# A change to a kernel

A Trainium2 kernel in raw Bass. Each change is traced through the code before it is run; then its result is given, and at the end why.

## The inputs

From the reference program:

~~~python
kernel_name = 'mk_perceiver_d2_seqx_r4_42bd12'
~~~

The reference program's inputs, by name, type and shape:

~~~text
x: float32 [1, 128, 256]
ctx_1024: float32 [1, 12544, 256]
mask_SxS_bc0: bool [128, 128]
L0_xattn_Wq: float32 [256, 256]
L0_xattn_Wk: float32 [256, 256]
L0_xattn_Wv: float32 [256, 256]
L0_xattn_hist_W: float32 [256, 512]
L0_xattn_hist_b: float32 [512]
L0_xattn_hist_ln_g: float32 [512]
L0_xattn_hist_ln_b: float32 [512]
L0_xattn_ctx_W1: float32 [512, 128]
L0_xattn_ctx_b1: float32 [128]
L0_xattn_ctx_W2: float32 [128, 1]
L0_xattn_ctx_b2: float32 [1]
L0_xattn_kg_W1: float32 [512, 256]
L0_xattn_kg_b1: float32 [256]
L0_xattn_kg_ln_g: float32 [256]
L0_xattn_kg_ln_b: float32 [256]
L0_xattn_kg_W2: float32 [256, 144]
L0_xattn_kg_b2: float32 [144]
L0_xattn_proj_W: float32 [256, 256]
L0_xattn_proj_b: float32 [256]
L0_attn_Wh: float32 [256, 256]
L0_attn_bh: float32 [256]
L0_attn_Wq: float32 [256, 256]
L0_attn_bq: float32 [256]
L0_attn_Wk: float32 [256, 256]
L0_attn_bk: float32 [256]
L0_attn_Wv: float32 [256, 256]
L0_attn_bv: float32 [256]
L0_attn_beta: float32 [256]
L0_attn_ln_w: float32 [256]
L0_attn_ln_b: float32 [256]
L0_attn_Wo: float32 [256, 256]
L0_attn_bo: float32 [256]
L0_ffn_Wg: float32 [16, 256]
L0_ffn_We_gate: float32 [16, 128, 256]
L0_ffn_We_up: float32 [16, 128, 256]
L0_ffn_We_down: float32 [16, 256, 128]
L0_ffn_Ws_gate: float32 [512, 256]
L0_ffn_Ws_up: float32 [512, 256]
L0_ffn_Ws_down: float32 [256, 512]
L0_ffn_Wsg: float32 [1, 256]
L1_xattn_Wq: float32 [256, 256]
L1_xattn_bq: float32 [256]
L1_xattn_Wo: float32 [256, 256]
L1_xattn_bo: float32 [256]
L1_attn_w_qkvff: float32 [1280, 256]
L1_attn_w_gated: float32 [256, 256]
L1_attn_b_gated: float32 [256]
L1_attn_w_proj: float32 [256, 256]
L1_attn_b_proj: float32 [256]
L1_attn_gn_w: float32 [256]
L1_attn_gn_b: float32 [256]
L1_attn_w_ff: float32 [256, 512]
L1_attn_rms_w: float32 [256]
L1_ffn_U1: float32 [256, 64]
L1_ffn_V1: float32 [64, 1024]
L1_ffn_b1: float32 [1024]
L1_ffn_U2: float32 [1024, 64]
L1_ffn_V2: float32 [64, 256]
L1_ffn_b2: float32 [256]
~~~

## The kernel

This version passes the check below. Parts that the changes do not touch are left out, as marked.

~~~python
from contextlib import ExitStack
import numpy as np
import concourse.bass as bass
from concourse import mybir
F32 = mybir.dt.float32
F32R = mybir.dt.float32r
U8 = mybir.dt.uint8
U32 = mybir.dt.uint32
ALU = mybir.AluOpType
ACT = mybir.ActivationFunctionType
AX_X = mybir.AxisListType.X
P = 128
T = 128
D = 256
KD = D // P
H = 16
HD = D // H
S = 12544
# ... lines 19 to 21 left out
CH = 256
NCH = S // CH
HB = CH // 2
PW = 2 * CH
NP = -(-NCH // 2)
GC = 8
GP = GC // 2
GW = GC * CH
# ... lines 30 to 35 stand in the diff
SUM_AT, MAX_COL, N_STAT = 2 * CT, 2 * CT + 1, 2 * CT + 2
QH = 4
QUARTERS = H // QH
BAND_ROWS = 2 * T
ROW_TOKENS = D // HD
NG = H // 2
VW = HD + 1
TILES = S // P
UT = 4
UK = UT * P
EU = -(-TILES // UT)
# ... lines 47 to 50 left out
LEAD = 3
NPB = 6
VT = 8
VG = -(-TILES // VT)
# ... lines 55 to 63 left out
        self.sem, self.names, self.at = sem, names.split(), 0
    def done(self, ins, name):
        assert self.names[self.at] == name, (self.names[self.at], name)
        self.at += 1
        ins.then_inc(self.sem, 1)
    def wait(self, eng, name):
        eng.wait_ge(self.sem, self.names.index(name) + 1)
def wait_at(eng, sem, value):
    if isinstance(value, int) and value <= 0:
        return
    eng.wait_ge(sem, value)
# ... lines 75 to 90 left out
def step_plan():
    steps, placed, turned = [], EU + LEAD, 1
# ... lines 93 to 102 left out
    at, out = 0, {}
    for name, width in parts:
# ... lines 105 to 113 left out
ACT_STEPS = """
g_w xT1 kT0 v0 kg_h kern_e
# ... lines 116 to 122 stand in the diff
probT2 probT3 o0 o0T x1 var2 xn2 xT2 v1
kv_blocks var_att gated1 gT x2 var3 xn3 xT3 g_neg hid0 hid1 mixed0 hid2 mixed1 hid3 mixed2 hid4 mixed3 x3 var4
xn4 xT4 q4_parts q_max q_stack o1 o1T x5 var5 xn5 xT5 ss5 xr xrT rot k_blocks5 scoreT0 scoreT1 scoreT2
scoreT3 gn_var y5n yT x5b var6 xn6 xT6 pT qT2 x6"""
CONST_COLS, N_CONST = pack_columns([
    ("ident", P), ("same_head", P), ("flip", P), ("sel_high", 4 * P), ("sel_low", 4 * P),
    ("iota", E)])
HIST_COLS, N_HIST = pack_columns([
# ... lines 131 to 142 left out
FFN_PIECES = 4
FFN_PIECE = N_FFN // FFN_PIECES
XW_COLS, N_XW = pack_columns([("x_w", KD * D), ("x_b", KD)])
# ... lines 146 to 154 left out
        at, width = CONST_COLS[name]
# ... lines 156 to 190 left out
def build_kernel(nc, k_scratch, v_scratch, ones_scratch, band_scratch, ctx_t, x_in, mask_in, mask_flip_in, const_in, hist_in, l0_in, rows0_in, xw_in, x_bo_in, x_o_in, l1_in, rows1_in, v_in,
                 tables_in, out):
    with ExitStack() as outer:
        def sem(name):
            return outer.enter_context(nc.semaphore(name))
        def sb(name, shape, dt=F32, scope=outer):
            return scope.enter_context(nc.sbuf_tensor(name, shape, dt))
        bank = outer.enter_context(nc.psum_tensor("bank", [P, 8, 512], F32))
# ... lines 199 to 203 left out
        ones = sb("ones", [P, 1])
        half_power = sb("half_power", [P, 2])
# ... lines 206 to 209 left out
        x_wts = sb("x_wts", [P, N_XW])
        zeros = sb("zeros", [P, H * BAND_ROWS * 3 // P])
        def part(tile, cols, name, k=None):
            at, width = cols[name]
            view = tile[:, at:at + width]
            return view if k is None else view.rearrange("p (k n) -> p k n", k=k)
        ident = part(const, CONST_COLS, "ident")
# ... lines 217 to 241 left out
        w2_wide = sb("w2_wide", [P, P], scope=la)
# ... lines 243 to 245 left out
        square = sb("square", [P, CT, CH], scope=la)
# ... lines 247 to 253 left out
        hidden = sb("hidden", [P, PW], scope=la)
        logits = sb("logits", [P, 2, GW], scope=la)
        pair_max = sb("pair_max", [P, 2, GP], scope=la)
        x_high = sb("x_high", [P, KD, D], F32R, scope=la)
# ... lines 258 to 264 stand in the diff
        hw_W = sb("hw_W", [P, KD * C2], scope=raw)
# ... lines 266 to 270 left out
        rows0 = sb("rows0", [1, N_ROWS0], scope=ab)
# ... lines 272 to 277 left out
        bands = sb("bands", [P, H, T, 3], scope=lb)
# ... lines 279 to 283 left out
        kern = sb("kern", [P, H, 9], scope=lb)
# ... lines 285 to 291 left out
        k_sig = sb("k_sig", [P, D], scope=lc)
# ... lines 293 to 298 left out
        att1 = sb("att1", [P, D], scope=lc)
        gT = sb("gT", [P, KD, T], scope=lc)
# ... lines 301 to 316 left out
        le = ExitStack()
# ... lines 318 to 323 left out
        neg_max = sb("neg_max", [P, 2, 32], F32R, scope=le)
        o_part = sb("o_part", [P, NG, T], scope=le)
# ... lines 326 to 338 stand in the diff
        v_w = sb("v_w", [64, N_V], scope=lh)
        rows1 = sb("rows1", [1, N_ROWS1], scope=lh)
# ... lines 341 to 346 stand in the diff
        sq = sb("sq", [P, D], scope=lf)
# ... lines 348 to 365 left out
        v_hist = {name: part(hw, HIST_COLS, name) for name in HIST_COLS}
# ... lines 367 to 374 left out
        dve_s = Steps(sem("dve_steps"), DVE_STEPS)
        act_s = Steps(sem("act_steps"), ACT_STEPS)
        pool_s = Steps(sem("pool_steps"), POOL_STEPS)
        h_loaded = [sem("h_loaded0"), sem("h_loaded1")]
        h_high, h_low, h_proj, h_sq = sem("h_high"), sem("h_low"), sem("h_proj"), sem("h_sq")
        h_add2, h_add1, h_ms, h_ve, h_rs = sem("h_add2"), sem("h_add1"), sem("h_ms"), sem("h_ve"), sem("h_rs")
        h_bc, h_rw, h_nm, h_eh = sem("h_bc"), sem("h_rw"), sem("h_nm"), sem("h_eh")
        h_w1, h_hid, h_w2, h_lg = sem("h_w1"), sem("h_hid"), sem("h_w2"), sem("h_lg")
        h_gm, h_p, h_ws = sem("h_gm"), sem("h_p"), sem("h_ws")
# ... lines 384 to 390 left out
        def pieces_of(group):
            lo, hi = GROUPS[group]
            at, width = lo % GC * CH, (hi - lo) * CH
            return [(part, c, at + part * GW // 2, min(GW // 2, width - part * GW // 2))
# ... lines 395 to 400 stand in the diff
        c_kp, c_kf, c_kh, c_kl = sem("c_kp"), sem("c_kf"), sem("c_kh"), sem("c_kl")
        c_vt, c_vc = sem("c_vt"), sem("c_vc")
        k_stored = [sem("k_stored0"), sem("k_stored1")]
        v_stored = [sem("v_stored0"), sem("v_stored1")]
        c_stack = [[sem(f"c_stack{b}{c}") for c in range(CHUNKS)] for b in range(2)]
        c_vals = [sem("c_vals0"), sem("c_vals1")]
        c_max, c_red, c_hm, c_nt = sem("c_max"), sem("c_red"), sem("c_hm"), sem("c_nt")
        c_sc, c_exp, c_wt = sem("c_sc"), sem("c_exp"), sem("c_wt")
# ... lines 409 to 414 stand in the diff
        exp_at, turn_at = {}, {}
# ... lines 416 to 423 left out
        def _(sp):
# ... lines 425 to 427 left out
            hist_src = ctx_t.rearrange("(k p) s -> p k s", p=P)
            def load_chunk(n):
                wait_at(sp, h_low, n - 1)
                sp.dma_start(hc_raw[:, n % 2], hist_src[:, :, n * CH:(n + 1) * CH]).then_inc(h_loaded[n % 2], 16)
            k_out = k_scratch.rearrange("w (m p) s -> w p m s", p=P)
            def store_keys(n):
                sp.wait_ge(c_kl, n + 1)
                cols = slice(n * CH, (n + 1) * CH)
# ... lines 436 to 453 stand in the diff
                    sp.dma_start(mask_bytes[:, 0], mask_in).then_inc(ld_mask, 16)
                    sp.dma_start(mask_bytes[:, 1], mask_flip_in).then_inc(ld_mask, 16)
                    sp.dma_start(rows_kg[:, :], rows0_in[:, 0:N_KG_ROWS]).then_inc(ld_kg, 16)
                    pool_s.wait(sp, "v_ones")
                    sp.dma_start(ones_scratch.rearrange("a (p k) -> (a p) k", k=TILES), ones_tile[:, :]).then_inc(c_ones, 16)
                    sp.dma_start(band_scratch.rearrange("h r j -> (h r j)").rearrange("(p k) -> p k", p=P),
                                 zeros[:, :]).then_inc(band_zeros, 16)
                if n % 6 == 5 and n // 6 - 1 in range(L0_PIECES):
# ... lines 462 to 486 stand in the diff
                    sp.wait_ge(c_sc, exp_at[EU * (s - 2) + ((c + 1) * CHUNK - 1) // UK][0] + 1)
                for at, which in ((0, 0), (HD, 1), (2 * HD + 1, 0)):
                    for hh in range(2):
                        row = 2 * HD * s + HD * hh
                        sp.dma_start(k_stack[s % 2][64 * hh + at:64 * hh + at + HD, cols].bitcast(F32),
                                     k_scratch[which, row:row + HD, cols]).then_inc(c_stack[s % 2][c], 16)
            def load_values(s):
                if s >= 2:
                    sp.wait_ge(c_wt, EU * (s - 1))
                sp.dma_start(vals[:, s % 2, :, 0:TILES * VW],
                             v_scratch[2 * s:2 * s + 2].rearrange("h p c -> p h c")).then_inc(c_vals[s % 2], 16)
# ... lines 498 to 500 left out
                    sp.dma_start(k_stack[b][row:row + 1, :].bitcast(F32), ones_scratch).then_inc(c_fill[b], 16)
# ... lines 502 to 510 stand in the diff
                load_keys(1, c)
# ... lines 512 to 517 left out
            sp.dma_start(x_o[:, :, :], x_o_in.rearrange("(k d) n -> d k n", d=HD)).then_inc(ld_xo, 16)
# ... lines 519 to 527 left out
        def _(pe):
            def product(out_ap, pairs):
                for n, (lhs, rhs) in enumerate(pairs):
                    last = nc.tensor.matmul(out_ap, lhs, rhs, start=(n == 0), stop=(n == len(pairs) - 1))
                return last
# ... lines 533 to 562 left out
            def weight_hidden(i, part_of):
                gb, at, width = i // GP % 2, i % GP * PW, pair_width(i)
# ... lines 565 to 567 left out
                if part_of == 0 and NP - 3 <= i < NP - 1:
                    pe.wait_ge(h_nm, CT * (NCH - 1))
                if part_of == 0 and i == NP - 1:
                    pe.wait_ge(h_hid, NP - 3)
# ... lines 572 to 576 left out
            def weight_logit(i):
# ... lines 578 to 584 stand in the diff
                wait_at(pe, c_vc, n)
                for m in range(KD):
                    cols = slice(m * P, (m + 1) * P)
                    last = product(bank[:, 7, m * CH:(m + 1) * CH],
                                   [(w[:, k, cols], v[:, b, k]) for k in range(KD)
                                    for w, v in ((x_high, hc_high), (x_low, hc_high), (x_high, hc_low))])
                last.then_inc(c_kp, 1)
            def values_turn(n):
                pe.wait_ge(c_kf, n + 1)
                for t in range(2):
                    for m in range(KD):
                        last = nc.tensor.transpose(bank[:, 7, t * D + m * P:t * D + (m + 1) * P],
                                                   k_full[:, n % 2, m, t * P:(t + 1) * P], ident)
                last.then_inc(c_vt, 1)
            dve_s.wait(pe, "x_parts")
            for n in range(NCH):
# ... lines 601 to 606 stand in the diff
                    spread_rstd(n - 1)
                if n % 2 == 1 and 0 <= (n - 7) // 2:
# ... lines 609 to 615 stand in the diff
            weight_hidden(NP - 3, 1)
            weight_logit(NP - 4)
# ... lines 618 to 628 stand in the diff
                    last = nc.tensor.transpose(bank[:, at, k * P:(k + 1) * P], src[:, k * P:(k + 1) * P], ident)
                pe_s.done(last, name_out)
            def bias(rows, cols, name, lo=0, width=None):
                at, n = cols[name]
                width = n if width is None else width
                return (ones_row[0:1, :], rows[0:1, at + lo:at + lo + width])
# ... lines 635 to 646 stand in the diff
            pe_s.done(product(bank[:, 0, 0:D], [(cc_wide[:, c], kg1[:, c]) for c in range(CT)]
                              + [bias(rows_kg, L0_ROWS, "kg_b1")]), "kg1")
# ... lines 649 to 658 left out
            for k in range(KD):
                last = nc.tensor.transpose(bank[:, 0, k * P:(k + 1) * P], kg_h[:, k * P:(k + 1) * P], ident)
            pe_s.done(last, "kg_t")
# ... lines 662 to 667 stand in the diff
                for hh in range(QH):
                    last = product(bank[:, 1 + b, hh * T:(hh + 1) * T],
# ... lines 670 to 700 left out
            dve_s.wait(pe, "o0T")
# ... lines 702 to 707 stand in the diff
            product(bank[:, 2, :], [(xT[:, k], kvh[:, k, 0:2 * D]) for k in range(KD)]
                    + [bias(rows0, L0_ROWS, "a_kvh", 0, 2 * D)])
            product(bank[:, 3, 0:D], [(xT[:, k], kvh[:, k, 2 * D:3 * D]) for k in range(KD)]
                    + [bias(rows0, L0_ROWS, "a_kvh", 2 * D, D)])
            for m in range(KD):
# ... lines 713 to 736 stand in the diff
            pe_s.done(product(bank[:, 1, 0:E + 1], [(xT[:, k], wg[:, k]) for k in range(KD)]), "gates")
            gate, up = part(wf, FFN_COLS, "gate", KD), part(wf, FFN_COLS, "up", KD)
# ... lines 739 to 750 left out
            def contract(r):
# ... lines 752 to 757 stand in the diff
                                                down[:, r * ER + n], start=True, stop=True)
# ... lines 759 to 762 left out
            pe.wait_ge(ld_ffn, 16 * FFN_PIECES)
# ... lines 764 to 923 left out
        def _(act):
            own = [0]
            def link(ins):
                own[0] += 1
                ins.then_inc(act_own, 1)
                act.wait_ge(act_own, own[0])
            A = nc.scalar.activation
            act.wait_ge(ld_hist, 32)
            act.wait_ge(ld_xw, 16)
            xb = part(x_wts, XW_COLS, "x_b")
            dve_s.wait(act, "hist_weights")
# ... lines 935 to 941 stand in the diff
                act.wait_ge(h_w1, i + 1)
                wait_at(act, h_w2, i)
                A(hidden[:, 0:width], bank[:, w1_bank(i), 0:width], ACT.Gelu, bias=v_hist["b1"]).then_inc(h_hid, 1)
            def features(i, c):
                group, at, width = i // GP, i % GP * PW, pair_width(i)
                if at % (GW // 2) == 0 and group >= 2:
                    act.wait_ge(h_ws, 2 * CT * (group - 2) + CT * (at // (GW // 2)) + c + 1)
                act.wait_ge(h_nm, CT * min(2 * i + 1, NCH - 1) + c + 1)
                A(eh[:, group % 2, c, at:at + width], normed[:, i % 2, c, 0:width], ACT.Gelu,
                  bias=v_hist["beta"][:, c:c + 1], scale=v_hist["g"][:, c:c + 1]).then_inc(h_eh, 1)
            def squares(n, half):
# ... lines 953 to 955 left out
                for c in (2 * half, 2 * half + 1):
                    ins = A(square[:, c, :], bank[:, 2 * (n % 2) + half, (c % 2) * CH:(c % 2 + 1) * CH], ACT.Square,
                            bias=b_centered[:, c:c + 1])
# ... lines 959 to 963 left out
            def weights(group):
                lo, hi = GROUPS[group]
                gb, cols = lo // GC % 2, slice(lo % GC * CH, (lo % GC + hi - lo) * CH)
# ... lines 967 to 970 left out
            def keys_full(n):
                act.wait_ge(c_kp, n + 1)
                wait_at(act, c_vt, n - 1)
                wait_at(act, c_kl, n - 1)
                for m in range(KD):
                    ins = A(k_full[:, n % 2, m, :], bank[:, 7, m * CH:(m + 1) * CH], ACT.Identity, bias=xb[:, m:m + 1])
                ins.then_inc(c_kf, 1)
            def values_copy(n):
                group, at = divmod(2 * n, VT)
                act.wait_ge(c_vt, n + 1)
                if at == 0:
                    wait_at(act, v_stored[group % 2], 16 * (group // 2))
                if n == 0:
                    pool_s.wait(act, "v_ones")
                A(vst[:, group % 2, :, at:at + 2, 0:HD].rearrange("p h t d -> p t h d"),
                  bank[:, 7, :].rearrange("p (t h d) -> p t h d", t=2, h=H), ACT.Copy).then_inc(c_vc, 1)
            high_part(0)
            high_part(1)
            def group_before(n):
                group = (n - GC - 7) // GC
# ... lines 991 to 995 left out
                    features(i, 2 * second + 1)
# ... lines 997 to 1009 stand in the diff
                    feature_pair(n - 1)
                if group_before(n) is not None:
# ... lines 1012 to 1017 stand in the diff
            feature_pair(NCH + 1)
# ... lines 1019 to 1035 stand in the diff
            act_s.done(A(v0[:, :], bank[:, 3, 0:D], ACT.Copy), "v0")
            dve_s.wait(act, "kg_n")
# ... lines 1038 to 1055 stand in the diff
            for r in range(E // ER + 1):
                pe_s.wait(act, f"expand{r}")
# ... lines 1058 to 1061 left out
            def maxima_row(s):
# ... lines 1063 to 1066 left out
                for hh in range(2):
                    row = 64 * hh + MAX_ROW
                    ins = A(q_stack[row:row + 1, s, :], bank[row:row + 1, at, 0:T], ACT.Copy)
                ins.then_inc(c_exp, 1)
            def exponentials(e):
                n, at = exp_at[e]
                width = T * len(unit_tiles(e % EU))
# ... lines 1074 to 1105 left out
        def _(pool):
# ... lines 1107 to 1116 left out
            pool_s.done(nc.gpsimd.memset(ones_tile[:, :], 1.0), "v_ones")
            def low_part(n, b):
                pool.wait_ge(h_high, n + 1)
                wait_at(pool, h_ws, n - 2 * GC)
                TT(hc_low[:, b], hc_raw[:, b], hc_high[:, b].bitcast(F32), ALU.subtract).then_inc(h_low, 1)
            def deviation(n):
                pool.wait_ge(h_ve, n + 1)
                wait_at(pool, h_bc, n)
                TT(h_rstd[:, :], h_var[:, :], half_power[:, 0:1].broadcast_to([P, 2]), ALU.pow).then_inc(h_rs, 1)
# ... lines 1126 to 1129 left out
            for m in range(NCH + 2):
                if 0 <= m - 2:
                    deviation(m - 2)
                if m < NCH:
# ... lines 1134 to 1143 stand in the diff
            power("gn_var", "gn_rstd", gn[:, 2, :], gn[:, 1, :])
            power("var6", "rstd6", rstd[:, :], var_eps[:, :])
        @block.vector
        def _(dve):
            V = nc.vector
            own = [0]
            def link(ins):
                own[0] += 1
                ins.then_inc(dve_own, 1)
                dve.wait_ge(dve_own, own[0])
            def done(ins, name):
                dve_s.done(ins, name)
                dve_s.wait(dve, name)
# ... lines 1157 to 1176 left out
            def keys_parts(n):
                b = n % 2
                dve.wait_ge(c_kf, n + 1)
                wait_at(dve, k_stored[b], 32 * (n // 2))
                V.tensor_copy(k_high[:, b], k_full[:, b]).then_inc(c_kh, 1)
                dve.wait_ge(c_kh, n + 1)
                V.tensor_tensor(k_low[:, b], k_full[:, b], k_high[:, b].bitcast(F32), ALU.subtract).then_inc(c_kl, 1)
# ... lines 1184 to 1188 left out
            def add_squares(n):
# ... lines 1190 to 1194 left out
                V.scalar_tensor_tensor(out=square1[:, :], in0=square2[:, 0, :], scalar=C2 * LN_EPS / P,
                                       in1=square2[:, 1, :], op0=ALU.add, op1=ALU.add).then_inc(h_add1, 1)
            def normalise(n, half):
                b, at = n % 2, n % 2 * CH
                dve.wait_ge(h_rw, n + 1)
                for c in (2 * half, 2 * half + 1):
                    wait_at(dve, h_eh, CT * (n // 2 - 2) + c + 1)
                    V.scalar_tensor_tensor(out=normed[:, n // 2 % 2, c, at:at + CH],
                                           in0=bank[:, 2 * b + half, (c % 2) * CH:(c % 2 + 1) * CH],
                                           scalar=b_centered[:, c:c + 1], in1=rstd_wide[:, :],
                                           op0=ALU.add, op1=ALU.mult).then_inc(h_nm, 1)
            def logit(i):
                group, at, width = group_of(i), i % GP * PW, pair_width(i)
                gb = i // GP % 2
                dve.wait_ge(h_w2, i + 1)
# ... lines 1210 to 1216 stand in the diff
                    V.tensor_reduce(group_stats[:, group, MAX_COL:MAX_COL + 1],
                                    pair_max[:, gb, pairs_of(group)[0] % GP:i % GP + 1], AX_X,
                                    ALU.max, negate=True).then_inc(h_gm, 1)
            def weighted_sum(group, half, c, lo, width):
                gb = GROUPS[group][0] // GC % 2
                dve.wait_ge(h_p, group + 1)
                part_of = eh[:, gb, c, lo:lo + width]
                V.tensor_tensor_reduce(part_of, part_of, logits[:, gb, lo:lo + width], 1.0, 0.0, ALU.mult, ALU.add,
                                       group_stats[:, group, half * CT + c:half * CT + c + 1]).then_inc(h_ws, 1)
# ... lines 1226 to 1234 left out
            def spread_x(name):
                dve.wait_ge(ld_small, 16)
                if name == "var1":
                    link(V.bn_stats(stats6[:, :], x[:, :]))
                    link(V.bn_aggr(mv[:, :], stats6[:, :]))
                    done(V.tensor_scalar(var_eps[:, :], mv[:, 1:2], LN_EPS, None, ALU.add), "var1")
                else:
# ... lines 1242 to 1249 stand in the diff
                group, piece = divmod(n - 2 * GC, GC)
                if 0 <= group:
# ... lines 1252 to 1271 left out
                weighted_sum(group, *p)
            logit(NP - 3)
# ... lines 1274 to 1280 stand in the diff
            for p in pieces_of(STEADY)[2:]:
                weighted_sum(STEADY, *p)
# ... lines 1283 to 1297 left out
            link(V.tensor_reduce(cc[:, :], g_cc[:, :, :].rearrange("p g (h c) -> p c (g h)", c=CT), AX_X, ALU.add))
# ... lines 1299 to 1306 stand in the diff
                src = x if src is None else src
# ... lines 1308 to 1310 left out
                pool_s.wait(dve, f"rstd{n}")
# ... lines 1312 to 1316 left out
            def turned(b):
                return bank[:, b, 0:D].rearrange("p (k t) -> p k t", k=KD)
            dve.wait_ge(ld_const, 16)
            def head_blocks(out, b, m, name=None):
                ins = V.tensor_tensor(out[:, m], b.unsqueeze(1).broadcast_to([P, 8, T]),
# ... lines 1322 to 1382 left out
            link(V.tensor_tensor(h_beta[:, :], bank[:, 3, 0:D], part(w0, L0_COLS, "beta"), ALU.add))
# ... lines 1384 to 1390 stand in the diff
            link(V.reciprocal(den[:, :], bank[:, 1, 0:D]))
# ... lines 1392 to 1394 left out
            link(V.tensor_tensor(att1[:, :], att1[:, :], part(w0, L0_COLS, "ln_w"), ALU.mult))
# ... lines 1396 to 1402 stand in the diff
            norm_turn(3)
# ... lines 1404 to 1489 left out
            done(V.tensor_copy(o1T[:, :].rearrange("p (b t) -> p b t", b=4), bank[0:HD, 0:4, :]), "o1T")
# ... lines 1491 to 1546 left out
def kernel(**inputs):
# ... lines 1548 to 1558 left out
    X, A, F = "L0_xattn_", "L0_attn_", "L0_ffn_"
# ... lines 1560 to 1569 left out
    rows0 = np.concatenate([a[X + "kg_b1"], a[X + "kg_b2"], a[X + "proj_b"]]
                           + [a[A + n][by_head] for n in ("bk", "bv", "bh")] + [a[A + "bo"]])[None]
# ... lines 1572 to 1594 left out
    k_scratch = nc.dram_tensor("k_scratch", (2, D, S), F32, kind="Internal").ap()
    v_scratch = nc.dram_tensor("v_scratch", (H, P, TILES * VW), F32, kind="Internal").ap()
    ones_scratch = nc.dram_tensor("ones_scratch", (1, S), F32, kind="Internal").ap()
    band_scratch = nc.dram_tensor("band_scratch", (H, BAND_ROWS, 3), F32, kind="Internal").ap()
# ... lines 1599 to 1601 left out
~~~

## The check

Each version is built for the chip and then run in the instruction-level simulator with its race detector on. The run must end, and the outputs must be finite and agree with the reference within bounds. A version can fail by a data race, a semaphore race, a deadlock, NaN or inf, wrong values, a read of memory that it has not written, or a refusal by the build. The simulator fills memory that was never written with NaN and refuses most reads of bytes that still belong to an earlier tile.

## Change 1, to the kernel above

~~~diff
--- before.py
+++ after.py
@@ -30,6 +30,10 @@
 GROUPS = [(8 * g, 8 * g + 8) for g in range(5)] + [(40, 44), (44, 48), (48, 49)]
 NGR = len(GROUPS)
 STEADY = 5
+LATER = 15
+EARLY = NCH - LATER
+VGE = -(-2 * EARLY // 8)
+LVT = 4
 FRONT_SLOT = 12
 C2 = 512
 CT = C2 // P
@@ -116,7 +120,7 @@
 prob0_0 prob0_1 prob0_2 prob0_3 kq1
 e_gate s_gate_e silu0 silu1 silu2 silu3 silu4 ffT gate1 hT"""
 POOL_STEPS = """
-half_power v_ones rstd1 rstd_kg rstd2 rstd_att rstd3 rstd4 rstd5 rms5 gn_rstd rstd6"""
+half_power v_ones rstd1 later_ones rstd_kg rstd2 rstd_att rstd3 rstd4 rstd5 rms5 gn_rstd rstd6"""
 DVE_STEPS = """
 hist_constants hist_weights x_parts mask var1 xn1 g_shift cc_wide history_done q_blocks0 var_kg kg_n att0_0 att0_1
 kg_hT att0_2 att0_3 kern_shift kernels s_max0 s_max1 probT0 s_max2 probT1 s_max3
@@ -258,7 +262,7 @@
         x_low = sb("x_low", [P, KD, D], F32R, scope=la)
         ones_tile = sb("ones_tile", [P, TILES], scope=la)
         k_full = sb("k_full", [P, 2, KD, CH], scope=la)
-        cc_wide = k_full[:, NCH % 2].rearrange("p m (c t) -> p (m c) t", t=P)
+        cc_wide = square[:, 0:2].rearrange("p m (c t) -> p (m c) t", t=P)
         k_high = sb("k_high", [P, 2, KD, CH], F32R, scope=la)
         k_low = sb("k_low", [P, 2, KD, CH], F32R, scope=la)
         raw = ExitStack()
@@ -326,13 +330,17 @@
         acc = sb("acc", [P, NG, 2, VW], scope=le)
         o_den = sb("o_den", [P, H], scope=le)
         o1 = sb("o1", [P, D], scope=le)
-        o1T = sb("o1T", [HD, H * T], scope=le)
         prob = sb("prob", [P, NPB, 2, UT * T], scope=le)
         k_stack1 = sb("k_stack1", [P, S], F32R, scope=le)
         vals = sb("vals", [P, 2, 2, TILES * VW + 16], scope=le)
         lg = ExitStack()
         k_stack0 = sb("k_stack0", [P, S], F32R, scope=lg)
         k_stack = (k_stack0, k_stack1)
+        later_raw = sb("later_raw", [P, 2, KD, CH], scope=lg)
+        later_full = sb("later_full", [P, 2, KD, CH], scope=lg)
+        later_high = sb("later_high", [P, 2, KD, CH], F32R, scope=lg)
+        later_low = sb("later_low", [P, 2, KD, CH], F32R, scope=lg)
+        later_vst = sb("later_vst", [P, 2, H, LVT, VW], scope=lg)
         lg.close()
         lh = ExitStack()
         w1 = sb("w1", [P, N_L1], scope=lh)
@@ -341,6 +349,7 @@
         x_o = sb("x_o", [HD, ROW_TOKENS, D], scope=lh)
         tab = sb("tab", [P, N_TABLES], scope=lh)
         x_bo = sb("x_bo", [1, D], scope=lh)
+        o1T = sb("o1T", [HD, H * T], scope=lh)
         lh.close()
         le.close()
         lf = ExitStack()
@@ -395,6 +404,8 @@
                     for part in range(-(-width // (GW // 2))) for c in range(CT)]
         def pieces_before(n):
             return sum(len(pieces_of(g)) for g, (lo, hi) in enumerate(GROUPS) if hi <= n)
+        def logit_bank(i):
+            return 4 if i >= NP - 4 else 6
         def w1_bank(i):
             return {NP - 3: 2, NP - 2: 3}.get(i, 5)
         PIECES = sum(len(pieces_of(g)) for g in range(NGR))
@@ -409,6 +420,10 @@
         c_ev, c_ot, c_fill, ld_rows0 = sem("c_ev"), sem("c_ot"), [sem("c_fill0"), sem("c_fill1")], sem("ld_rows0")
         ld_kg = sem("ld_kg")
         c_ones = sem("c_ones")
+        l_loaded = [sem("l_loaded0"), sem("l_loaded1")]
+        l_kp, l_kf, l_vt, l_vc, l_kh, l_kl = sem("l_kp"), sem("l_kf"), sem("l_vt"), sem("l_vc"), sem("l_kh"), sem("l_kl")
+        l_k_stored = [sem("l_k_stored0"), sem("l_k_stored1")]
+        l_v_stored = [sem("l_v_stored0"), sem("l_v_stored1")]
         band_zeros, band_stored = sem("band_zeros"), sem("band_stored")
         band_loaded = [sem(f"band_loaded{b}") for b in range(QUARTERS)]
         exp_ring = Ring(EXP_BANKS)
@@ -436,18 +451,17 @@
                 sp.dma_start(k_out[0, :, :, cols], k_high[:, n % 2].bitcast(F32)).then_inc(k_stored[n % 2], 16)
                 sp.dma_start(k_out[1, :, :, cols], k_low[:, n % 2].bitcast(F32)).then_inc(k_stored[n % 2], 16)
             def store_values(g):
-                sp.wait_ge(c_vc, min(VT // 2 * (g + 1), NCH))
-                tiles = min(VT, TILES - g * VT)
+                sp.wait_ge(c_vc, min(VT // 2 * (g + 1), EARLY))
+                tiles = min(VT, 2 * EARLY - g * VT)
                 sp.dma_start(v_scratch[:, :, g * VT * VW:(g * VT + tiles) * VW].rearrange("h p (k c) -> p h k c", c=VW),
                              vst[:, g % 2, :, 0:tiles, :]).then_inc(v_stored[g % 2], 16)
-            for n in range(NCH + 8):
-                if n < NCH:
-                    load_chunk(n)
+            for n in range(NCH):
+                load_chunk(n)
                 if n == 1:
                     sp.dma_start(x_wts[:, :], xw_in).then_inc(ld_xw, 16)
-                if 0 <= n - 4 < NCH:
+                if 0 <= n - 4 < EARLY:
                     store_keys(n - 4)
-                if n % 4 == 0 and 0 <= n // 4 - 2 and n // 4 - 2 < VG - 1:
+                if n % 4 == 0 and 0 <= n // 4 - 2 and n // 4 - 2 < VGE:
                     store_values(n // 4 - 2)
                 if n == 7:
                     sp.dma_start(x[:, :], x_in).then_inc(ld_small, 16)
@@ -462,25 +476,44 @@
                     lo = (n // 6 - 1) * L0_PIECE
                     hi = min(lo + L0_PIECE, N_L0)
                     sp.dma_start(w0[:, lo:hi], l0_in[:, lo:hi]).then_inc(ld_l0, 16)
-            store_values(VG - 1)
-            dve_s.wait(sp, "history_done")
-            sp.dma_start(rows0[:, :], rows0_in).then_inc(ld_rows0, 16)
+            def load_later(i):
+                wait_at(sp, l_kp, i - 1)
+                n = EARLY + i
+                sp.dma_start(later_raw[:, i % 2], hist_src[:, :, n * CH:(n + 1) * CH]).then_inc(l_loaded[i % 2], 16)
+            def store_later(i):
+                cols = slice((EARLY + i) * CH, (EARLY + i + 1) * CH)
+                sp.wait_ge(l_kl, i + 1)
+                sp.dma_start(k_out[0, :, :, cols], later_high[:, i % 2].bitcast(F32)).then_inc(l_k_stored[i % 2], 16)
+                sp.dma_start(k_out[1, :, :, cols], later_low[:, i % 2].bitcast(F32)).then_inc(l_k_stored[i % 2], 16)
+            def store_later_values(g):
+                first = 2 * EARLY + g * LVT
+                tiles = min(LVT, TILES - first)
+                sp.wait_ge(l_vc, min(LVT // 2 * (g + 1), LATER))
+                sp.dma_start(v_scratch[:, :, first * VW:(first + tiles) * VW].rearrange("h p (k c) -> p h k c", c=VW),
+                             later_vst[:, g % 2, :, 0:tiles, :]).then_inc(l_v_stored[g % 2], 16)
             def load_ffn(n):
                 lo = n * FFN_PIECE
                 sp.dma_start(wf[:, lo:lo + FFN_PIECE],
                              l0_in[:, N_L0 + lo:N_L0 + lo + FFN_PIECE]).then_inc(ld_ffn, 16)
-            load_ffn(0)
-            sp.wait_ge(band_zeros, 16)
-            dve_s.wait(sp, "kernels")
-            sp.dma_start(band_scratch[:, T - 2:T + 1, :].rearrange("h r j -> h (r j)").unsqueeze(0),
-                         kern[0:1]).then_inc(band_stored, 16)
-            sp.wait_ge(band_stored, 16)
-            for b in range(QUARTERS):
-                sp.dma_start(bands[:, QH * b:QH * b + QH].rearrange("p h t j -> p h (t j)"),
-                             bass.AP(band_scratch.tensor, b * QH * BAND_ROWS * 3,
-                                     [[3, P], [BAND_ROWS * 3, QH], [1, T * 3]])).then_inc(band_loaded[b], 16)
-            for n in range(1, FFN_PIECES):
-                load_ffn(n)
+            for b in range(2):
+                sp.wait_ge(k_stored[b], 32 * ((EARLY + 1 - b) // 2))
+                sp.wait_ge(v_stored[b], 16 * ((VGE + 1 - b) // 2))
+            load_later(0)
+            load_later(1)
+            for i in range(LATER):
+                if i + 2 < LATER:
+                    load_later(i + 2)
+                store_later(i)
+                if i == 3:
+                    dve_s.wait(sp, "history_done")
+                    sp.dma_start(rows0[:, :], rows0_in).then_inc(ld_rows0, 16)
+                    load_ffn(0)
+                if i == 8:
+                    for n in range(1, FFN_PIECES):
+                        load_ffn(n)
+                if i >= 2 and i % 2 == 0:
+                    store_later_values(i // 2 - 1)
+            store_later_values((LATER - 1) // 2)
             def load_keys(s, c):
                 cols = slice(c * CHUNK, (c + 1) * CHUNK)
                 if s >= 2:
@@ -502,9 +535,13 @@
             dve_s.wait(sp, "x1")
             sp.wait_ge(c_ones, 16)
             fill(0)
+            for b in range(2):
+                sp.wait_ge(l_k_stored[b], 32 * ((LATER + 1 - b) // 2))
             for c in range(CHUNKS):
                 load_keys(0, c)
             dve_s.wait(sp, "x3")
+            for b in range(2):
+                sp.wait_ge(l_v_stored[b], 16 * (((LATER + 1) // 2 + 1 - b) // 2))
             load_values(0)
             fill(1)
             for c in range(CHUNKS):
@@ -578,7 +615,9 @@
                 width = pair_width(i)
                 pe.wait_ge(h_hid, i + 1)
                 wait_at(pe, h_lg, i)
-                nc.tensor.matmul(bank[:, 6, 0:width], w2_wide[:, :], hidden[:, 0:width],
+                if i == NP - 4:
+                    pe.wait_ge(h_rw, NCH)
+                nc.tensor.matmul(bank[:, logit_bank(i), 0:width], w2_wide[:, :], hidden[:, 0:width],
                                  start=True, stop=True).then_inc(h_w2, 1)
             def keys_product(n):
                 b = n % 2
@@ -601,6 +640,7 @@
                 project(n, 0)
                 if 1 <= n:
                     mean_square(n - 1)
+                if 1 <= n <= EARLY:
                     values_turn(n - 1)
                 project(n, 1)
                 if 1 <= n:
@@ -609,7 +649,32 @@
                     weight_logit((n - 7) // 2)
                 if 0 <= (n - 5) // 2:
                     weight_hidden((n - 5) // 2, (n - 5) % 2)
-                keys_product(n)
+                if n < EARLY:
+                    keys_product(n)
+            later_pe = [0]
+            def keys_later():
+                i = later_pe[0]
+                later_pe[0] += 1
+                if i == 0:
+                    pe.wait_ge(c_vc, EARLY)
+                if i < LATER:
+                    pe.wait_ge(l_loaded[i % 2], 16 * (i // 2 + 1))
+                    wait_at(pe, l_kf, i)
+                    xw_later = part(x_wts, XW_COLS, "x_w", KD)
+                    for m in range(KD):
+                        last = product(bank[:, 7, m * CH:(m + 1) * CH],
+                                       [(xw_later[:, k, m * P:(m + 1) * P], later_raw[:, i % 2, k]) for k in range(KD)])
+                    last.then_inc(l_kp, 1)
+                if i >= 1:
+                    pe.wait_ge(l_kf, i)
+                    if i == 1:
+                        pe.wait_ge(h_lg, NP - 4)
+                    wait_at(pe, l_vc, i - 1)
+                    for t in range(2):
+                        for m in range(KD):
+                            last = nc.tensor.transpose(bank[:, 6, t * D + m * P:t * D + (m + 1) * P],
+                                                       later_full[:, (i - 1) % 2, m, t * P:(t + 1) * P], ident)
+                    last.then_inc(l_vt, 1)
             mean_square(NCH - 1)
             weight_hidden(NP - 3, 0)
             spread_rstd(NCH - 1)
@@ -618,11 +683,12 @@
             weight_hidden(NP - 2, 0)
             weight_hidden(NP - 2, 1)
             weight_logit(NP - 3)
-            values_turn(NCH - 1)
             weight_hidden(NP - 1, 0)
             weight_hidden(NP - 1, 1)
             weight_logit(NP - 2)
             weight_logit(NP - 1)
+            keys_later()
+            keys_later()
             def turn(name_in, src, name_out, at=0, banks=None):
                 dve_s.wait(pe, name_in)
                 for k in range(KD):
@@ -635,12 +701,15 @@
             pe.wait_ge(ld_l0, 16 * L0_PIECES)
             pe.wait_ge(h_nm, CT * NCH)
             turn("xn1", xn, "xn1_t")
+            keys_later()
             act_s.wait(pe, "xT1")
             wq, wk, wv = (part(w0, L0_COLS, n, KD) for n in ("x_q", "x_k", "x_v"))
             for m in range(KD):
                 product(bank[:, 1, m * T:(m + 1) * T], [(wq[:, k, m * P:(m + 1) * P], xT[:, k]) for k in range(KD)])
                 product(bank[:, 2, m * T:(m + 1) * T], [(wk[:, k, m * P:(m + 1) * P], xT[:, k]) for k in range(KD)])
             pe_s.done(product(bank[:, 3, 0:D], [(xT[:, k], wv[:, k]) for k in range(KD)]), "qkv0")
+            keys_later()
+            keys_later()
             pe.wait_ge(ld_kg, 16)
             dve_s.wait(pe, "cc_wide")
             kg1, kg2 = part(w0, L0_COLS, "kg1", CT), part(w0, L0_COLS, "kg2", KD)
@@ -662,6 +731,8 @@
             dve_s.wait(pe, "kg_hT")
             pe_s.done(product(bank[:, 0, 0:H * 9], [(kg_hT[:, k], kg2[:, k]) for k in range(KD)]
                               + [bias(rows_kg, L0_ROWS, "kg_b2")]), "kg2")
+            for _ in range(4):
+                keys_later()
             def convolve(b):
                 pe.wait_ge(band_loaded[b], 16)
                 dve_s.wait(pe, f"att0_{b}")
@@ -702,6 +773,7 @@
             wo = part(w0, L0_COLS, "x_proj", KD)
             pe_s.done(product(bank[:, 1, 0:D], [(oT[:, k], wo[:, k]) for k in range(KD)]
                               + [bias(rows0, L0_ROWS, "proj_b")]), "proj0")
+            keys_later()
             turn("xn2", xn, "xn2_t")
             dve_s.wait(pe, "xT2")
             kvh, aq, ao = part(w0, L0_COLS, "a_kvh", KD), part(w0, L0_COLS, "a_q", KD), part(w0, L0_COLS, "a_o", KD)
@@ -713,24 +785,31 @@
                 last = product(bank[:, 4, m * T:(m + 1) * T],
                                [(aq[:, k, m * P:(m + 1) * P], xT[:, k]) for k in range(KD)])
             pe_s.done(last, "qkvh1")
+            keys_later()
             act_s.wait(pe, "kq1")
             dve_s.wait(pe, "v1")
             for m in range(KD):
                 nc.tensor.matmul(bank[:, 5, m * P:(m + 1) * P], k_sig[:, m * P:(m + 1) * P], v_lin[:, m * P:(m + 1) * P],
                                  start=True, stop=True)
             for m in range(KD):
-                last = nc.tensor.matmul(bank[:, 6, m:m + 1], k_sig[:, m * P:(m + 1) * P], ones[:, :],
+                last = nc.tensor.matmul(bank[:, 5, D + m:D + m + 1], k_sig[:, m * P:(m + 1) * P], ones[:, :],
                                         start=True, stop=True)
             pe_s.done(last, "kv1")
+            keys_later()
             dve_s.wait(pe, "kv_blocks")
             for m in range(KD):
                 nc.tensor.matmul(bank[:, 0, m * P:(m + 1) * P], q_sig[:, m], kv[:, m], start=True, stop=True)
                 last = nc.tensor.matmul(bank[:, 1, m * P:(m + 1) * P], q_sig[:, m], k_sum[:, m], start=True, stop=True)
             pe_s.done(last, "num_den")
-            turn("gated1", att1, "gated1_t", at=7)
+            keys_later()
+            keys_later()
+            turn("gated1", att1, "gated1_t")
             dve_s.wait(pe, "gT")
             pe_s.done(product(bank[:, 2, 0:D], [(gT[:, k], ao[:, k]) for k in range(KD)]
                               + [bias(rows0, L0_ROWS, "a_bo")]), "proj1")
+            keys_later()
+            keys_later()
+            assert later_pe[0] == LATER + 1
             turn("xn3", xn, "xn3_t")
             dve_s.wait(pe, "xT3")
             wg = part(w0, L0_COLS, "gates", KD)
@@ -752,6 +831,8 @@
                 dve_s.wait(pe, f"hid{r}")
                 if r >= 1:
                     dve_s.wait(pe, f"mixed{r - 1}")
+                else:
+                    pe.wait_ge(l_vc, LATER)
                 if r < E // ER:
                     for n in range(ER):
                         last = nc.tensor.matmul(bank[:, 6 + n // 2, (n % 2) * D:(n % 2 + 1) * D], hid[:, r % 2, n],
@@ -935,7 +1016,7 @@
             def high_part(n):
                 act.wait_ge(h_loaded[n % 2], 16 * (n // 2 + 1))
                 wait_at(act, h_proj, 2 * (n - 1))
-                wait_at(act, c_kp, n - 1)
+                wait_at(act, c_kp, min(n - 1, EARLY))
                 A(hc_high[:, n % 2], hc_raw[:, n % 2], ACT.Copy).then_inc(h_high, 1)
             def hide_act(i):
                 width = pair_width(i)
@@ -997,13 +1078,14 @@
             for n in range(NCH):
                 if n % 2 == 1 and 0 <= (n - 7) // 2:
                     hide_act((n - 7) // 2)
-                if 1 <= n:
+                if 1 <= n <= EARLY:
                     keys_full(n - 1)
                 squares(n, 0)
                 if 1 <= n and n + 1 < NCH:
                     high_part(n + 1)
+                if 1 <= n <= EARLY:
+                    values_copy(n - 1)
                 if 1 <= n:
-                    values_copy(n - 1)
                     widen(n - 1)
                 squares(n, 1)
                 if group_before(n - 1) is not None:
@@ -1012,6 +1094,26 @@
                     weights(group_before(n))
                 else:
                     feature_pair(n)
+            later_act = [0]
+            def copies_later():
+                i = later_act[0]
+                later_act[0] += 1
+                if i < LATER:
+                    act.wait_ge(l_kp, i + 1)
+                    wait_at(act, l_vt, i - 1)
+                    wait_at(act, l_kl, i - 1)
+                    for m in range(KD):
+                        ins = A(later_full[:, i % 2, m, :], bank[:, 7, m * CH:(m + 1) * CH], ACT.Identity, bias=xb[:, m:m + 1])
+                    ins.then_inc(l_kf, 1)
+                if i >= 1:
+                    group, at = divmod(2 * (i - 1), LVT)
+                    act.wait_ge(l_vt, i)
+                    if at == 0:
+                        wait_at(act, l_v_stored[group % 2], 16 * (group // 2))
+                    if i == 1:
+                        pool_s.wait(act, "later_ones")
+                    A(later_vst[:, group % 2, :, at:at + 2, 0:HD].rearrange("p h t d -> p t h d"),
+                      bank[:, 6, :].rearrange("p (t h d) -> p t h d", t=2, h=H), ACT.Copy).then_inc(l_vc, 1)
             widen(NCH - 1)
             hide_act(NP - 4)
             feature_pair(NCH)
@@ -1019,17 +1121,19 @@
             hide_act(NP - 3)
             feature_pair(NCH + 2)
             feature_pair(NCH + 3)
-            keys_full(NCH - 1)
             hide_act(NP - 2)
-            values_copy(NCH - 1)
             weights(STEADY)
             hide_act(NP - 1)
             weights(STEADY + 1)
             weights(STEADY + 2)
+            copies_later()
             dve_s.wait(act, "g_shift")
             act_s.done(A(g_w[:, :], g_w[:, :], ACT.Exp), "g_w")
+            copies_later()
             pe_s.wait(act, "xn1_t")
             act_s.done(A(xT[:, :, :], bank[:, 0, 0:D].rearrange("p (k t) -> p k t", k=KD), ACT.Copy), "xT1")
+            for _ in range(3):
+                copies_later()
             pe_s.wait(act, "qkv0")
             dve_s.wait(act, "history_done")
             act_s.done(A(kT[:, :, :], bank[:, 2, 0:D].rearrange("p (m t) -> p m t", m=KD), ACT.Copy), "kT0")
@@ -1038,18 +1142,34 @@
             act_s.done(A(kg_h[:, :], kg_n[:, :], ACT.Gelu), "kg_h")
             dve_s.wait(act, "kern_shift")
             act_s.done(A(kern[:, :, :], kern[:, :, :], ACT.Exp), "kern_e")
+            act.wait_ge(band_zeros, 16)
+            dve_s.wait(act, "kernels")
+            act.dma_start(band_scratch[:, T - 2:T + 1, :].rearrange("h r j -> h (r j)").unsqueeze(0),
+                          kern[0:1]).then_inc(band_stored, 16)
+            copies_later()
+            act.wait_ge(band_stored, 16)
+            for b in range(QUARTERS):
+                act.dma_start(bands[:, QH * b:QH * b + QH].rearrange("p h t j -> p h (t j)"),
+                              bass.AP(band_scratch.tensor, b * QH * BAND_ROWS * 3,
+                                      [[3, P], [BAND_ROWS * 3, QH], [1, T * 3]])).then_inc(band_loaded[b], 16)
+            for _ in range(3):
+                copies_later()
             for h in range(H):
                 if h % QH == 0:
                     dve_s.wait(act, f"s_max{h // QH}")
                 ins = A(conv[:, h, :], conv[:, h, :], ACT.Exp, bias=s_max[:, h:h + 1], accum_out=s_sum[:, h:h + 1])
                 if h % QH == QH - 1:
                     act_s.done(ins, f"prob0_{h // QH}")
+            copies_later()
             pe_s.wait(act, "qkvh1")
             dve_s.wait(act, "xT2")
             link(A(k_sig[:, :], bank[:, 2, 0:D], ACT.Sigmoid))
             abq = part(w0, L0_COLS, "a_bq")
             link(A(q_sig[:, 0, :], bank[:, 4, 0:T], ACT.Sigmoid, bias=abq[:, 0:1]))
             act_s.done(A(q_sig[:, 1, :], bank[:, 4, T:2 * T], ACT.Sigmoid, bias=abq[:, 1:2]), "kq1")
+            for _ in range(6):
+                copies_later()
+            assert later_act[0] == LATER + 1
             dve_s.wait(act, "g_neg")
             act_s.done(A(e_gate[:, :], e_log[:, 0:E], ACT.Exp, bias=g_neg[:, :]), "e_gate")
             act_s.done(A(s_gate[:, :], e_log[:, E:E + 1], ACT.Exp, scale=-1.0), "s_gate_e")
@@ -1134,10 +1254,31 @@
                     low_part(m, m % 2)
                 if m == FRONT_SLOT + 1:
                     power("var1", "rstd1", rstd[:, :], var_eps[:, :])
+            def parts_later(i):
+                b = i % 2
+                pool.wait_ge(l_kf, i + 1)
+                wait_at(pool, l_k_stored[b], 32 * (i // 2))
+                nc.gpsimd.tensor_copy(later_high[:, b], later_full[:, b]).then_inc(l_kh, 1)
+                pool.wait_ge(l_kh, i + 1)
+                TT(later_low[:, b], later_full[:, b], later_high[:, b].bitcast(F32), ALU.subtract).then_inc(l_kl, 1)
+            for b in range(2):
+                pool.wait_ge(k_stored[b], 32 * ((EARLY + 1 - b) // 2))
+                pool.wait_ge(v_stored[b], 16 * ((VGE + 1 - b) // 2))
+            pool_s.done(nc.gpsimd.memset(later_vst[:, :, :, :, HD:VW], 1.0), "later_ones")
+            for i in range(0, 4):
+                parts_later(i)
             power("var_kg", "rstd_kg", rstd[:, :], var_eps[:, :])
+            for i in range(4, 9):
+                parts_later(i)
             power("var2", "rstd2", rstd[:, :], var_eps[:, :])
+            for i in range(9, 11):
+                parts_later(i)
             power("var_att", "rstd_att", rstd[:, :], var_eps[:, :])
+            for i in range(11, 13):
+                parts_later(i)
             power("var3", "rstd3", rstd[:, :], var_eps[:, :])
+            for i in range(13, LATER):
+                parts_later(i)
             power("var4", "rstd4", rstd[:, :], var_eps[:, :])
             power("var5", "rstd5", rstd[:, :], var_eps[:, :])
             power("ss5", "rms5", r_one[:, 1:2], r_one[:, 0:1], 1)
@@ -1210,7 +1351,7 @@
                 if i % GP == 0 and i >= 2 * GP:
                     dve.wait_ge(h_ws, pieces_before((i // GP - 1) * GC))
                     dve.wait_ge(h_gm, i // GP - 1)
-                V.tensor_scalar(logits[:, gb, at:at + width], bank[:, 6, 0:width], v_hist["b2"], None, ALU.add,
+                V.tensor_scalar(logits[:, gb, at:at + width], bank[:, logit_bank(i), 0:width], v_hist["b2"], None, ALU.add,
                                 ALU.max, accum_out=pair_max[:, gb, i % GP:i % GP + 1]).then_inc(h_lg, 1)
                 if i == pairs_of(group)[-1]:
                     dve.wait_ge(h_lg, i + 1)
@@ -1242,8 +1383,9 @@
                     pool_s.wait(dve, "rstd1")
                     done(V.tensor_scalar(xn[:, :], x[:, :], mv[:, 0:1], rstd[:, :], ALU.subtract, ALU.mult), "xn1")
             for n in range(NCH):
-                if 0 <= n - 1:
+                if 1 <= n <= EARLY:
                     keys_parts(n - 1)
+                if 1 <= n:
                     variance(n - 1)
                 if n % 2 == 0 and 0 <= (n - 8) // 2:
                     logit((n - 8) // 2)
@@ -1274,7 +1416,6 @@
             for group, p in left[5:]:
                 weighted_sum(group, *p)
             logit(NP - 2)
-            keys_parts(NCH - 1)
             for p in pieces_of(STEADY)[0:2]:
                 weighted_sum(STEADY, *p)
             logit(NP - 1)
@@ -1299,8 +1440,8 @@
             link(V.tensor_scalar(cc[:, :], cc[:, :], g_one[:, :], None, ALU.mult))
             done(V.tensor_copy(cc_wide[:, :, :], cc[:, :].unsqueeze(2).broadcast_to([P, CT, P])), "cc_wide")
             for b in range(2):
-                dve.wait_ge(k_stored[b], 32 * ((NCH + 1 - b) // 2))
-                dve.wait_ge(v_stored[b], 16 * ((VG + 1 - b) // 2))
+                dve.wait_ge(k_stored[b], 32 * ((EARLY + 1 - b) // 2))
+                dve.wait_ge(v_stored[b], 16 * ((VGE + 1 - b) // 2))
             dve.wait_ge(pe_s.sem, 1)
             done(V.memset(gone[:, :], 0.0), "history_done")
             def layer_norm(n, src=None):
@@ -1384,7 +1525,7 @@
             done(V.tensor_copy(v_lin[:, :], bank[:, 2, D:2 * D]), "v1")
             pe_s.wait(dve, "kv1")
             link(V.tensor_tensor(kv[:, :, :], turned(5), same_head.unsqueeze(1).broadcast_to([P, KD, P]), ALU.mult))
-            link(V.tensor_copy(gT[:, 0, 0:KD], bank[:, 6, 0:KD]))
+            link(V.tensor_copy(gT[:, 0, 0:KD], bank[:, 5, D:D + KD]))
             done(V.tensor_tensor(k_sum[:, :, :], same_head.unsqueeze(1).broadcast_to([P, KD, P]),
                                  gT[:, 0, 0:KD].unsqueeze(2).broadcast_to([P, KD, P]), ALU.mult), "kv_blocks")
             pe_s.wait(dve, "num_den")
@@ -1396,7 +1537,7 @@
             link(V.tensor_tensor(att1[:, :], att1[:, :], part(w0, L0_COLS, "ln_b"), ALU.add))
             done(V.tensor_tensor(att1[:, :], att1[:, :], h_beta[:, :], ALU.mult), "gated1")
             pe_s.wait(dve, "gated1_t")
-            done(V.tensor_copy(gT[:, :, :], turned(7)), "gT")
+            done(V.tensor_copy(gT[:, :, :], turned(0)), "gT")
             pe_s.wait(dve, "proj1")
             done(V.scalar_tensor_tensor(out=x[:, :], in0=bank[:, 2, 0:D], scalar=0.0, in1=x[:, :], op0=ALU.max,
                                         op1=ALU.add), "x2")
~~~

### Trace

1. The hunks, in diff order.
- Constants: LATER 15, EARLY 34, VGE 9, LVT 4. The Pool list gains `later_ones`.
- `cc_wide` moves from `k_full` to `square[:, 0:2]`. `o1T` moves from `le` to `lh`. Five `later_*` tiles join `lg` after `k_stack0`.
- `logit_bank` gives bank 4 from pair 21 on. Twelve semaphores are added.
- SP: the main loop is cut to 49 trips, then come later loads and stores. The band DMAs leave SP, and more waits precede `load_keys` and `load_values`.
- PE: `keys_later` on banks 7 and 6. The kv1 sum moves to bank 5, gated1 to bank 0, and a wait precedes the first `down` matmul.
- ACT: a clamped `c_kp` wait, `copies_later`, and the band DMAs.
- Pool: `parts_later`. DVE: early key parts only, new bank reads, new store counts.

2. Coverage. Early chunks are 0..33 and later ones 34..48. `store_keys(n - 4)` reaches 33 at n=37. `store_values` runs g=0..8 at n=8..40; g=8 waits `c_vc` for min(36,34)=34 and stores min(8,68-64)=4 tiles, so tiles 0..67 are written. Later groups 0..6 go at i=2,4..14 and group 7 last: first=68+28=96, tiles=2. Tiles 68..97 are covered.

3. Is anything lost when SP's loop shrinks from 57 to 49 trips? `n % 6 == 5` used to admit n=53, piece 7; now n=47, piece 6, is the last. `L0_PIECES` is in left-out lines, so eight pieces would starve `ld_l0`. The printed code does not show eight. This stays open as a residual risk.

4. Call counts. PE: 2+1+2+4+1+1+1+2+2=16. ACT: 1+1+3+1+3+1+6=16. Both asserts want 16. Pool ranges 0-3, 4-8, 9-10, 11-12, 13-14 give 15.

5. Buffer hazards, first trips.
- `later_raw[i%2]`: `wait_at(sp, l_kp, i - 1)`; load 2 waits 1, so product 0 has read.
- `later_full`: ACT i=2 waits `l_vt` 1 and `l_kl` 1, so both readers of slot 0 are done.
- `later_high/low`: i=2 waits `l_k_stored[0]` 32, both DMAs of chunk 0.
- `later_vst`: ACT i=5 has 2*4=8, group 2, at 0, and waits `l_v_stored[0]` 16. i=11 is group 5 and waits 32 on slot 1.
- Last: i=14 waits `l_k_stored[0]` 32*7=224, the chunks 0,2..12.
Each semaphore slot gets the next chunk's or group's increments only after the consumer's step, so no mixed fill of two chunks or groups can meet a wait. The Trainium skill's page on DMA requires the full count per in-flight slot, and these counts are full.

6. Banks. Bank 7: product 0 waits `c_vc` 34, the last early copy; product i waits `l_kf` i. Bank 6: the first transpose waits `h_lg` 21, and logits 0..20 are the users of bank 6; later ones wait `l_vc` i-1. Bank 4 for pair 21: `pe.wait_ge(h_rw, NCH)` comes after `spread_rstd(NCH-1)`, and ACT's `widen(NCH - 1)` precedes `hide_act(NP - 4)`, so it can be met. Does `down` at banks 6 and 7 meet pending reads? `pe.wait_ge(l_vc, LATER)` closes bank 6 and, through ACT order, bank 7.

7. The kv1 sum in bank 5 at columns 256 and 257 uses start=True beside finished columns 0..255. The PSUM page says `first_mm` clears bits and not data, so the finished products stay. DVE reads `bank[:, 5, D:D + KD]` after `kv1`. Gated1 at bank 0: DVE consumed the numerator before `gated1`, and PE waits `gT` before xn3 overwrites bank 0.

8. Deadlock, walked by phase.
- PE 1 needs ACT 0. PE 2 needs `l_kf` 2, from ACT 1 before its `xn1_t` wait; ACT 1 needs `later_ones`, which Pool gives after the early stores (17 pairs per slot; 5 and 4 value groups).
- PE 3,4 follow qkv0, and ACT 2..4 precede its qkv0 wait. Pool parts 0..3 need `l_kf` 4, met, so `rstd_kg` arrives.
- PE 5..8 follow kg2; ACT 5..8 follow `kernels`. SP i=3 waits `history_done`, which DVE reaches before var_kg. Pool 4..8 then free `rstd2`.
- PE 9 after proj0, ACT 9 before qkvh1. PE 10 needs `l_kf` 10, met. PE 11 needs `l_kf` 11: ACT 10 follows kq1, and needs only qkvh1.

9. The tail. ACT 13 needs `l_kl` 12, that is part 11, which Pool runs after `rstd_att`. Is that a cycle? `var_att` needs num_den, which PE issues before PE 12 and 13. PE 13 needs `l_kf` 13 from ACT 12, with `l_kl` 11 from part 10, before `rstd_att`. No cycle. ACT 14 needs part 12, also before `rstd3`. PE 14 and 15 then complete before xn3; parts 13,14 precede `rstd4` and have `l_kf` 15.

10. Clamped `wait_at(act, c_kp, min(n - 1, EARLY))`: for n≥36 it asks 34, the last key product; `h_proj` guards the remaining reads of `hc_high`. Pool's `hc_low` is behind `h_high`.

11. Band DMAs on ACT wait `band_zeros`, `kernels` and then `band_stored` 16; PE still waits `band_loaded`. `load_ffn(1..3)` follows `store_later(8)`, whose `l_kl` 9 needs ACT 8, after `kernels`.

12. `cc_wide` in `square`: 2*256 columns split to 4 by 128, the right shape. Squares of chunk 48 were summed before its rstd and normalise, which precede the final statistics on DVE.

13. Space and aliasing. `later_*` takes 4*4096+8704=25088 bytes, less 8192 for `o1T`: +16896. The total cannot be formed from the printed lines. Loads and Pool writes wait for every early key and value store, which implies `k_full`, `k_high`, `k_low`, `vst`, `x_high` and `x_low` are finished. An overlap with another tile still in use in the tail would race; the offsets hang on left-out lines. `o1T` is written after the last even stack is used.

14. Operands: Pool touches only SBUF; matmuls are fp32 pairs; `later_vst` column 16 is set by `later_ones` before its first store. All legal.

15. Weighing: every printed count, slot and order closes. The riskiest new access is the load of `later_raw` during the history tail, held by the `k_stored` and `v_stored` waits on SP. What remains is placement and the L0 piece count, both unseen. The forecast is a pass.

Verdict before the run: it passes the check (chance of passing: 66 in 100).

### Result

The version passed the check. It also gave the right result on a Trainium2 chip.

## Why change 1 passed

A near version read memory that it had not written, or went out of bounds:

~~~text
RuntimeError: Attempt to read data for sbuf tensor later_vst (id: 122) accessed memory that's potentially conflicting with
  - vst (line 201, 
~~~

From that version to this one:

~~~diff
--- before.py
+++ after.py
@@ -121,5 +121,5 @@
 e_gate s_gate_e silu0 silu1 silu2 silu3 silu4 ffT gate1 hT"""
 POOL_STEPS = """
-half_power v_ones rstd1 rstd_kg rstd2 rstd_att rstd3 rstd4 rstd5 rms5 gn_rstd rstd6"""
+half_power v_ones rstd1 later_ones rstd_kg rstd2 rstd_att rstd3 rstd4 rstd5 rms5 gn_rstd rstd6"""
 DVE_STEPS = """
 hist_constants hist_weights x_parts mask var1 xn1 g_shift cc_wide history_done q_blocks0 var_kg kg_n att0_0 att0_1
@@ -1111,6 +1111,6 @@
                     if at == 0:
                         wait_at(act, l_v_stored[group % 2], 16 * (group // 2))
-                    if i <= 4:
-                        dve_s.wait(act, "mask")
+                    if i == 1:
+                        pool_s.wait(act, "later_ones")
                     A(later_vst[:, group % 2, :, at:at + 2, 0:HD].rearrange("p h t d -> p t h d"),
                       bank[:, 6, :].rearrange("p (t h d) -> p t h d", t=2, h=H), ACT.Copy).then_inc(l_vc, 1)
@@ -1262,4 +1262,8 @@
                 pool.wait_ge(l_kh, i + 1)
                 TT(later_low[:, b], later_full[:, b], later_high[:, b].bitcast(F32), ALU.subtract).then_inc(l_kl, 1)
+            for b in range(2):
+                pool.wait_ge(k_stored[b], 32 * ((EARLY + 1 - b) // 2))
+                pool.wait_ge(v_stored[b], 16 * ((VGE + 1 - b) // 2))
+            pool_s.done(nc.gpsimd.memset(later_vst[:, :, :, :, HD:VW], 1.0), "later_ones")
             for i in range(0, 4):
                 parts_later(i)
~~~

The value rows are VW = 17 wide, but ACT's copy into `later_vst[:, group % 2, :, at:at + 2, 0:HD]` writes only columns 0 to 15. `store_later_values` sends all 17 columns to `v_scratch`, so column 16 must be written under the new name before the first store. `nc.gpsimd.memset(later_vst[:, :, :, :, HD:VW], 1.0)` does so for both slots. Pool first waits for all early key and value stores (`k_stored`, `v_stored`), so the old `vst` bytes have been read out. ACT waits for `later_ones` at i=1, before its first `l_vc` increment. SP's first later value store needs `l_vc` 2, so it follows the memset.

The near version has neither memset nor `later_ones`; in place of the `later_ones` wait its ACT waits for `mask`, which writes nothing in `later_vst`. The message says a read of `later_vst` met bytes potentially conflicting with `vst`. The message as printed does not name the instruction, but the only read of `later_vst` in the code is the DMA in `store_later_values`, and column 16 is the only part of its source that no instruction of the near version writes. The deciding rule comes from the checker, as stated with the check and shown by the message: most reads, under a new name, of bytes that still belong to an earlier tile are refused, and this DMA's read is one of them.

The trace in hindsight. The forecast was right. Step 14 decided it: "`later_vst` column 16 is set by `later_ones` before its first store"; step 8 adds Pool's waits before the memset. Step 15 ranked `later_raw` as the riskiest access, while the near failure lay in `later_vst`. A statement in step 8 is false: it says ACT 10 "needs only qkvh1". It also follows `xT2` and waits for `l_kp` 11, `l_vt` 9 and `l_kl` 9 before it gives `l_kf` 11, and for `l_vt` 10 before its value copy. All are met: PE 10 gives `l_kp` 11 and `l_vt` 10, and part 8 precedes `rstd2`. Steps 3 and 13 left the piece count and placement open because of left-out lines; the pass settles both for the checker. Steps 7 and 13 also rested on unprinted lines for the numerator read and for what orders the write of `o1T`.

To carry over. When a staging tile is replaced by a new one over old bytes, compare the columns its compute copies write with those its DMA reads. Any constant column must be written again under the new name, after the old tile's stores and before the first new store.
